# A change to a kernel

A Trainium2 kernel in raw Bass. Each change is traced through the code before it is run; then its result is given, and at the end why.

## The inputs

From the reference program:

~~~python
kernel_name = 'mk_adj_preln_d1_adj_768_d8fa71'
_drawn_inputs = setup_inputs
def setup_inputs(seed: int = 0):
    np.random.seed(seed)
    _w = jnp.asarray
    def _rec_inputs():
        import jax
        import jax.numpy as jnp
        _gk = jax.random.key(seed)
        x = -0.0004039 + 1 * jax.random.normal(jax.random.fold_in(_gk, 1), (128, 64, 768), jnp.float32)
        _w = (1.0 + jnp.arange(64, dtype=jnp.float32)) ** -0.5
        _w = _w / _w.mean()
        _pij = jnp.clip(0.125 * _w[:, None] * _w[None, :], 0.0, 1.0)
        _a = jax.random.uniform(jax.random.fold_in(_gk, 2), (128, 64, 64)) < _pij
        _af = _a.astype(jnp.float32)
        adj = _af
        return x, adj
    x, adj = _rec_inputs()
    def _L0_gnn_setup():
        import jax, jax.numpy as jnp
        import numpy as np
        B, S, H, L = (32, 512, 768, 2)
        def _layer_norm(z, a, b, eps=0.001):
            mu = jnp.mean(z, axis=-1, keepdims=True)
            sigma = jnp.std(z, axis=-1, keepdims=True, ddof=1)
            return (z - mu) / (sigma + eps) * a + b
        key = jax.random.key(seed)
        ks = jax.random.split(key, 6)
        hidden_state = jax.random.normal(ks[0], (B, S, H), dtype=jnp.float32)
        adjacency_matrix = (jax.random.uniform(ks[1], (B, S, S)) < 0.2).astype(jnp.float32)
        W_left = 0.05 * jax.random.normal(ks[2], (L, H, H), dtype=jnp.float32)
        W_right = 0.05 * jax.random.normal(ks[3], (L, H, H), dtype=jnp.float32)
        W_lin = 0.05 * jax.random.normal(ks[4], (L, H, H), dtype=jnp.float32)
        b_lin = jnp.zeros((L, H), dtype=jnp.float32)
        ln_a = jnp.ones((L, H), dtype=jnp.float32)
        ln_b = jnp.zeros((L, H), dtype=jnp.float32)
        return {'hidden_state': hidden_state, 'adjacency_matrix': adjacency_matrix, 'W_left': W_left, 'W_right': W_right, 'W_lin': W_lin, 'b_lin': b_lin, 'ln_a': ln_a, 'ln_b': ln_b}
    _L0_gnn_all = _L0_gnn_setup()
    _L0_gnn_in = {k: v for k, v in _L0_gnn_all.items() if k in ('W_left', 'W_right', 'W_lin', 'b_lin', 'ln_a', 'ln_b', )}
    del _L0_gnn_all
    return {
        "x": x,
        "adj": adj,
        "L0_gnn_W_left": _L0_gnn_in["W_left"],
        "L0_gnn_W_right": _L0_gnn_in["W_right"],
        "L0_gnn_W_lin": _L0_gnn_in["W_lin"],
        "L0_gnn_b_lin": _L0_gnn_in["b_lin"],
        "L0_gnn_ln_a": _L0_gnn_in["ln_a"],
        "L0_gnn_ln_b": _L0_gnn_in["ln_b"],
    }
def setup_inputs(seed=0):
    import zlib
    import numpy as np
    out = dict(_drawn_inputs(seed))
    spreads = {'L0_gnn_b_lin': (0.0, 0.1), 'L0_gnn_ln_a': (1.0, 0.2), 'L0_gnn_ln_b': (0.0, 0.1)}
    factors = {}
    for name, (base, spread) in spreads.items():
        noise = np.random.default_rng([zlib.crc32(name.encode()), seed]).standard_normal(out[name].shape)
        drawn = base * np.exp(spread * noise) if base else spread * noise
        out[name] = jnp.asarray(drawn.astype(out[name].dtype))
    for name, factor in factors.items():
        out[name] = (out[name] * factor).astype(out[name].dtype)
    return out
~~~

## The kernel

This version passes the check below. Parts that the changes do not touch are left out, as marked.

~~~python
from contextlib import ExitStack
import concourse.bass as bass
from concourse import mybir
P = 128
F32 = mybir.dt.float32
F16 = mybir.dt.float16
ALU = mybir.AluOpType
ACT = mybir.ActivationFunctionType
W_SCALE = 2.0 ** 6
ATT_SCALE = 2.0 ** 11
LN_X_EPS = 1e-5
LN_EPS = 1e-3
DEN_EPS = 1e-10
A11, A12, A21, A22, S2, S3, S1, S4 = range(8)
# ... lines 15 to 17 left out
RING = 3
TILES = (0, 2, 1, 3)
def wait(eng, sem, count):
    if isinstance(count, int) and count <= 0:
        return
    eng.wait_ge(sem, count)
def build(nc, x, adj_rows, adj_pairs, w_chunks, b_lin, ln_a, ln_b, out):
    NGROUP, _, GG, S = adj_rows.shape
    H = x.shape[1]
    K = H // P
    HK = K // 2
    HALF = H // 2
    PAIRS = 4
    ROWS = PAIRS * P
    UNITS = 2 * NGROUP
# ... lines 33 to 36 left out
    with ExitStack() as ctx:
        def sb(name, shape, dt=F32):
            return ctx.enter_context(nc.sbuf_tensor(name, shape, dt))
        def sem(name):
            return ctx.enter_context(nc.semaphore(name))
# ... lines 42 to 46 left out
        hops = [sb(f"hop{i}", [P, 8, K, 2 * P], F16) for i in range(2)]
# ... lines 48 to 53 left out
        xr = sb("xr", [P, 2, H])
        ring = sb("ring", [P, RING, 2, HALF], F16)
        z = sb("z", [P, 2, H])
        res = sb("res", [P, 2, H])
        blin_bc = sb("blin_bc", [P, H])
        a_bc = sb("a_bc", [P, H])
        b_bc = sb("b_bc", [P, H])
# ... lines 61 to 64 left out
        att_hi = sb("att_hi", [P, PAIRS, P], F16)
        att_lo = sb("att_lo", [P, PAIRS, P], F16)
# ... lines 67 to 75 left out
        c_bn = sb("c_bn", [P, 2, 2, 6])
        c_mv = sb("c_mv", [P, PAIRS, 2])
        c_sd = sb("c_sd", [P, PAIRS])
        c_den = sb("c_den", [P, PAIRS])
        c_scale = sb("c_scale", [P, PAIRS])
# ... lines 81 to 86 stand in the diff
                raw_of(v_lo[:].rearrange("p a h -> p (a h)").bitcast(F32))]
               + [raw_of(hop_flat[:, 2 * H * i:2 * H * (i + 1)]) for i in range(4)])
        W_SLOT = (0, 1, 2, 3, 4, 5, 6, 0, 1) + (0, 1, 2, 0, 0, 5, 6, 0, 1)
        W_TURN = [W_SLOT[:c + 1].count(W_SLOT[c]) for c in range(2 * WCH)]
        W_BEFORE = [max([b for b in range(c) if W_SLOT[b] == W_SLOT[c]], default=-1) for c in range(2 * WCH)]
        mask_flat = mask[:].rearrange("p g r -> p (g r)")
        m_flat = [m_hi[:].rearrange("p b o s r -> p (b o s r)"), m_lo[:].rearrange("p b o s r -> p (b o s r)")]
# ... lines 94 to 106 stand in the diff
        ps_s = ctx.enter_context(nc.psum_tensor("ps_s", [P, GG, S], F32))
        ps_c = ctx.enter_context(nc.psum_tensor("ps_c", [P, 2, 512], F32))
        s_p = {i: sem(f"p{i}_done") for i in range(1, 8)}
# ... lines 110 to 123 left out
        s_v11 = sem("v_c11_done")
        s_v22 = sem("v_c22_done")
        s_v12 = sem("v_c12_done")
        s_v21 = sem("v_c21_done")
# ... lines 128 to 130 left out
        s_um = sem("um_done")
# ... lines 132 to 141 left out
        s_c_bn = sem("c_bn_done")
# ... lines 143 to 146 left out
        s_z1 = sem("z_times_a_done")
        s_z2 = sem("z_affine_done")
        s_final = sem("final_done")
# ... lines 150 to 156 left out
        s_lo = sem("h_lo_done")
# ... lines 158 to 164 left out
        s_op = [sem(f"operand_in{o}") for o in range(8)]
        s_x_in = [sem(f"x_in{t}") for t in range(2)]
        s_x_first = [sem(f"x_first_in{t}") for t in range(2)]
# ... lines 168 to 173 stand in the diff
        s_ab = sem("ab_in")
        def all_units(unit):
            for n in range(UNITS):
                unit(n, n // NGROUP, n % 2)
        def is_unit(n, which):
            return n == which
        def has_before(n):
            return not is_unit(n, 0)
        def has_next(n):
            return not is_unit(n, UNITS - 1)
        def next_layer(n, layer):
            return 1 if is_unit(n, NGROUP - 1) else layer
        def before_layer(n, layer):
# ... lines 187 to 194 stand in the diff
                     18: (17, 0), 20: (17, 1)}}
        W_ORDER = [CHUNKS[n][slot] for n in sorted(CHUNKS) for slot in sorted(CHUNKS[n])]
        def w_count(c, step):
# ... lines 198 to 200 left out
        def chunk_at(n, slot):
            return CHUNKS.get(n, {}).get(slot)
        def chunk_home(c, step, which):
            c %= WCH
            t = which[0] if c < K else which[1]
            at = slice(c * P, (c + 1) * P) if c < K else slice((c - K) * P, (c - K + 1) * P)
            return t[:, STEPS[step], :, at].rearrange("p a k c -> p (a k) c")
# ... lines 208 to 210 left out
        def piece_at(rows, i):
# ... lines 212 to 220 left out
        def piece_ring(r, i):
            if r < 2:
                return first_ring[2 * i + r]
            return ring[:, i % RING]
        def sum_count(r, i):
            k = {S1: 0, S3: 1, S2: 2, S4: 3}[i]
# ... lines 227 to 235 left out
        def v_at(j, c):
            return j + (2 if c in (21, 22) else 0), slice((1 - c % 2) * HALF, (2 - c % 2) * HALF)
        def m_at(t, c):
            return t[:, 0 if c in (11, 12) else 1, :, 1 - c % 2, :]
        def slot_of(c):
# ... lines 241 to 248 stand in the diff
            def load_chunk(c):
                if W_BEFORE[c] >= 0:
                    sp.wait_ge(s_w_lo, w_count(W_BEFORE[c], 3))
                for s in range(2):
                    sp.dma_start(raw[W_SLOT[c]][:, s], w_chunks[c, :, s]).then_inc(s_w_in[W_SLOT[c]], 16)
            def load_rows(n, layer, j):
                r = 2 * (n + 1) + j
                sp.wait_ge(s_lo, 8 * r)
                if layer == 1:
                    sp.sem_inc(s_carrier, 1)
                g = n + 1 - layer * NGROUP
                if layer == 1:
                    for i in range(2):
                        sp.wait_ge(s_out[i], 32 * (g + 1))
                src = h1 if layer else x
                for t in range(2):
                    sp.dma_start(xr[:, t, :], src[bass.ds(g * ROWS + (j + 2 * t) * P, P), :]).then_inc(s_x_in[t], 16)
            def transpose(n, r, i):
                sp.wait_ge(s_lo, piece_count(r, i))
                sp.sem_inc(s_carrier, 1)
                if (r == 2 and i in (A11, A21, S2, S1)) or (r == 2 * NGROUP + 2 and i in (S2, S1)):
                    if r == 2:
                        sp.wait_ge(s_w_lo, w_count({A11: 3, A21: 4, S2: 5, S1: 6}[i], 3))
                    else:
                        sp.wait_ge(s_w_lo, w_count({S2: 14, S1: 15}[i], 3))
                    sp.sem_inc(s_carrier, 1)
                buf, j = (0, r) if r < 2 else (place["buf"], place["pair"])
                sp.dma_start_transpose(hop[buf][i][:, :, j * P:(j + 1) * P],
                                       piece_ring(r, i).rearrange("p a f -> p (a f)")).then_inc(s_op[i], 16)
            place = {}
            def load_adj(n, layer):
                g = n - layer * NGROUP
                wait(sp, s_v_lo, 8 * (n - 1) + 7)
                if n == 0:
                    sp.wait_ge(s_op[S1], 32)
                sp.dma_start(mask[:], adj_rows[g]).then_inc(s_adj_in, 16)
                wait(sp, s_att, n)
                sp.dma_start(adj_e[:], adj_pairs[g]).then_inc(s_adje_in, 16)
            def load_res(n, i):
# ... lines 288 to 296 stand in the diff
                    sp.wait_ge(s_z2, c + 1)
# ... lines 298 to 304 stand in the diff
                nl = next_layer(n, layer)
                r = 2 * (n + 1)
                ends, begins = is_unit(n, NGROUP - 1), is_unit(n, NGROUP)
                if begins:
                    sp.wait_ge(s_p[7], 5 * n)
                    load_chunk(14)
                    sp.wait_ge(s_p[3], 5 * n)
                    load_chunk(15)
                if has_next(n):
                    place["buf"] = 1 - par
                    load_rows(n, nl, 0)
                if first:
# ... lines 317 to 324 stand in the diff
                    load_chunk(16)
                    sp.wait_ge(s_v12, 2 * NGROUP)
                    sp.dma_start(blin_bc[:], b_lin[1:2, :].broadcast_to([P, H])).then_inc(s_blin, 16)
                if before == 1:
                    load_res(n - 1, 0)
                    load_res(n - 1, 1)
                if ends:
                    load_chunk(9)
                if has_next(n):
                    if has_before(n):
                        sp.wait_ge(s_p[4], 5 * n)
                        sp.sem_inc(s_carrier, 1)
                    place["pair"] = 0
                    for i in (A11, A12, A21, A22):
# ... lines 339 to 364 left out
                if begins:
                    sp.wait_ge(s_z2, 4 * NGROUP)
                    sp.dma_start(a_bc[:], ln_a[1:2, :].broadcast_to([P, H])).then_inc(s_ab, 16)
                    sp.dma_start(b_bc[:], ln_b[1:2, :].broadcast_to([P, H])).then_inc(s_ab, 16)
                if ends:
                    load_chunk(12)
                if has_next(n):
                    place["pair"] = 1
                    for i in (A11, A12, A21, A22):
                        transpose(n, r + 1, i)
                    for i in (S2, S3, S1, S4):
# ... lines 376 to 378 left out
            for t in range(2):
                sp.dma_start(xr[:, t, :], x[2 * t * P:(2 * t + 1) * P, :]).then_inc(s_x_in[t], 16)
            for t in range(2):
# ... lines 382 to 388 stand in the diff
            load_chunk(3)
            for r in range(2):
                transpose(0, r, A22)
            for i in (S2, S3, S1, S4, A21):
                for r in range(2):
                    transpose(0, r, i)
# ... lines 395 to 408 stand in the diff
        def _(pool):
            steps = [0]
# ... lines 411 to 414 left out
            def weight_sums(c, half):
# ... lines 416 to 420 left out
                nc.gpsimd.tensor_tensor(b11, b12, b11, ALU.subtract).then_inc(s_wt, 1)
                nc.gpsimd.tensor_tensor(b12, b22, b12, ALU.subtract).then_inc(s_wt, 1)
                pool.wait_ge(s_w_lo, w_count(c, 1))
                pool.wait_ge(s_wt, 4 * c + 2)
                nc.gpsimd.tensor_tensor(b22, b22, b11, ALU.subtract).then_inc(s_wt, 1)
                pool.wait_ge(s_wt, 4 * c + 3)
                nc.gpsimd.tensor_tensor(b21, b21, b22, ALU.subtract).then_inc(s_wt, 1)
# ... lines 428 to 432 left out
            def h_lo(r, i):
                pool.wait_ge(s_hi, piece_count(r, i))
                to = piece_ring(r, i)
                nc.gpsimd.tensor_tensor(to[:, 1, :], piece_at(pair_rows(r), i), to[:, 0, :], ALU.subtract
                                        ).then_inc(s_lo, 1)
            def h_sum(r, i):
                rows = pair_rows(r)
# ... lines 440 to 445 left out
                elif i == S2:
                    pool.wait_ge(s_sum, sum_count(r, S1))
# ... lines 448 to 454 left out
            def c_pow(n, i):
                pool.wait_ge(s_c_mv, 4 * n + i + 1)
                nc.gpsimd.tensor_tensor(c_sd[:, i:i + 1], c_mv[:, i, 1:2], half_pow[:], ALU.pow).then_inc(s_c_sd, 1)
# ... lines 458 to 461 left out
            def unit(n, layer, par):
                before, nl, r = has_before(n), next_layer(n, layer), 2 * (n + 1)
                place["pair"] = 0
                def chunk(slot):
                    at = chunk_at(n, slot)
# ... lines 467 to 476 left out
                for slot in (5, 6):
                    chunk(slot)
                if has_next(n):
                    h_lo(r, A11)
                for slot in (7, 8):
                    chunk(slot)
# ... lines 483 to 486 left out
                if has_next(n):
                    h_lo(r, A21)
                    h_lo(r, A22)
                    for i in (S1, S3, S2, S4):
# ... lines 491 to 497 stand in the diff
                chunk(14)
                if has_next(n):
                    h_lo(r, S3)
# ... lines 501 to 507 stand in the diff
                for slot in (18, 19, 20):
                    chunk(slot)
# ... lines 510 to 516 left out
                if has_next(n):
                    h_lo(r + 1, A21)
                    h_lo(r + 1, A22)
                    for i in (S1, S3, S2, S4):
# ... lines 521 to 542 left out
            pool.wait_ge(s_lo, 4)
# ... lines 544 to 551 left out
        def _(act):
            def weight_hi(c, half):
                for step in (2 * half, 2 * half + 1):
                    if step == 0:
                        act.wait_ge(s_w_in[W_SLOT[c]], 32 * W_TURN[c])
                        if c >= WCH:
                            own = c - WCH
                            job = 5 * (NGROUP - 1) + (own // 2 if own < K else 4)
                            act.wait_ge(s_p[4], job + 1)
# ... lines 561 to 565 left out
            def relu(r, t, layer):
                rows = pair_rows(r)[:, t, :]
                if layer == 0:
                    q = 2 * place["pair"] + t
                    act.wait_ge(s_x_bias, 2 * r + t + 1)
                    nc.scalar.activation(rows, rows, ACT.Relu, scale=x_scale[:, q:q + 1], bias=x_bias[:, q:q + 1]
                                         ).then_inc(s_relu, 1)
                else:
                    act.wait_ge(s_x_in[t], 16 * r)
                    nc.scalar.activation(rows, rows, ACT.Relu).then_inc(s_relu, 1)
# ... lines 576 to 585 stand in the diff
                    act.wait_ge(s_op[(S1, S4, S3)[i]], 16 * r)
                if i in (A11, A12, A21, A22):
                    act.wait_ge(s_relu, 2 * r + (1 if i in (A11, A12) else 2))
# ... lines 589 to 591 left out
            def t1(n, par, i):
                if i == 0:
                    wait(act, s_v_lo, v_count(n - 1, 1, 11) if has_before(n) else 0)
                else:
                    act.wait_ge(s_m_lo, m_count(3 * n + i - 1, 11))
                act.wait_ge(s_p[1], 5 * n + i + 1)
                nc.scalar.activation(stage[:, 0, :], ps_a[:, (par + i) % 2, :], ACT.Copy, scale=INV).then_inc(s_t1, 1)
            def u2(n, par, i):
                if i == 0:
                    wait(act, s_v_lo, v_count(n - 1, 1, 21) if has_before(n) else 0)
                else:
                    act.wait_ge(s_m_lo, m_count(3 * n + i - 1, 21))
                act.wait_ge(s_p[6], 5 * n + i + 1)
                nc.scalar.activation(stage[:, 1, :], ps_a[:, (par + i) % 2, :], ACT.Copy, scale=INV).then_inc(s_u2, 1)
            def u4(n, par, i):
                if i == 0:
                    wait(act, s_v_lo, v_count(n - 1, 1, 22) if has_before(n) else 0)
                else:
                    act.wait_ge(s_m_lo, m_count(3 * n + i - 1, 22))
                act.wait_ge(s_p[5], 5 * n + i + 1)
                nc.scalar.activation(stage[:, 2, :], ps_a[:, (par + i) % 2, :], ACT.Copy, scale=INV).then_inc(s_u4, 1)
            def m_high(n, par, i, c):
                job = 3 * n + i
                if c == 11:
                    wait(act, s_s, job)
# ... lines 617 to 621 left out
                if c == 12:
                    act.wait_ge(s_p[3], 5 * n + i + 1)
# ... lines 624 to 627 left out
            def v_high(n, j, c):
                if (j, c) == (0, 11):
                    wait(act, s_av, 4 * n)
                    act.wait_ge(s_v11, 2 * n + 1)
                elif c == 11:
                    act.wait_ge(s_v11, 2 * n + j + 1)
                elif c == 22:
                    act.wait_ge(s_v22, 2 * n + j + 1)
                elif c == 21:
                    act.wait_ge(s_v21, 2 * n + j + 1)
                else:
                    act.wait_ge(s_v12, 2 * n + j + 1)
                tile, cols = v_at(j, c)
                src = mask_flat[:, 0:HALF] if c == 12 else stage[:, slot_of(c), 0:HALF]
                nc.scalar.activation(v_hi[:, tile, cols], src, ACT.Copy).then_inc(s_v_hi, 1)
            def softmax(n):
                wait(act, s_att_lo, 2 * n)
                act.wait_ge(s_um, n + 1)
# ... lines 646 to 649 left out
            def unit(n, layer, par):
                before, prep, nl, r = has_before(n), has_next(n), next_layer(n, layer), 2 * (n + 1)
                def chunk(slot):
                    at = chunk_at(n, slot)
# ... lines 654 to 777 left out
        def _(dve):
# ... lines 779 to 784 left out
            def first_lo(r, i):
                dve.wait_ge(s_hi, piece_count(r, i))
                to = piece_ring(r, i)
                nc.vector.tensor_tensor(to[:, 1, :], piece_at(pair_rows(r), i), to[:, 0, :], ALU.subtract
                                        ).then_inc(s_lo, 1)
            place = {}
            def first_sum(i):
# ... lines 792 to 794 left out
                nc.vector.tensor_tensor(piece_at(z, i), piece_at(z, a), piece_at(z, b),
                                        ALU.add if i == S1 else ALU.subtract).then_inc(s_sum_first, 1)
            def x_stats(r, t):
                q = 2 * place["pair"] + t
                rows = pair_rows(r)[:, t, :]
# ... lines 800 to 803 left out
                for i in range(2):
                    nc.vector.bn_stats(x_bn[:, q, i, :], rows[:, i * HALF:(i + 1) * HALF]).then_inc(s_x_bn, 1)
# ... lines 806 to 811 left out
            def x_shift(r, t):
                q = 2 * place["pair"] + t
                dve.wait_ge(s_x_scale, 2 * r + t + 1)
                nc.vector.scalar_tensor_tensor(x_bias[:, q:q + 1], x_mv[:, q, 0:1], -1.0, x_scale[:, q:q + 1],
                                               ALU.mult, ALU.mult).then_inc(s_x_bias, 1)
            def c11(n, i):
                dve.wait_ge(s_p[2], 5 * n + i + 1)
# ... lines 819 to 821 left out
            def c22(n, par, i):
                dve.wait_ge(s_p[7], 5 * n + i + 1)
                dve.wait_ge(s_u4, 3 * n + i + 1)
                nc.vector.scalar_tensor_tensor(stage[:, 2, :], ps_b[:, (par + i) % 2, :], INV, stage[:, 2, :],
                                               ALU.mult, ALU.add).then_inc(s_c22, 1)
            def c21(n, par, i):
                dve.wait_ge(s_p[4], 5 * n + i + 1)
                dve.wait_ge(s_u2, 3 * n + i + 1)
                nc.vector.scalar_tensor_tensor(stage[:, 1, :], ps_b[:, (par + i) % 2, :], INV, stage[:, 1, :],
                                               ALU.mult, ALU.add).then_inc(s_c21, 1)
            def m_low(n, par, i, c):
                dve.wait_ge(s_m_hi, m_count(3 * n + i, c))
                if c == 12:
                    nc.vector.scalar_tensor_tensor(m_at(m_lo, 12), m_part(ps_a[:, (par + i) % 2, :]), INV,
                                                   m_at(m_hi, 12), ALU.mult, ALU.subtract).then_inc(s_m_lo, 1)
                else:
                    nc.vector.tensor_tensor(m_at(m_lo, c), m_part(stage[:, slot_of(c), :]), m_at(m_hi, c),
                                            ALU.subtract).then_inc(s_m_lo, 1)
            def v_t1(n, par, j):
                if n in (0, NGROUP) and j == 0:
                    dve.wait_ge(s_blin, 16 if n == 0 else 32)
# ... lines 843 to 846 left out
                dve.wait_ge(s_p[1], 5 * n + 4 + j)
                nc.vector.scalar_tensor_tensor(stage[:, 0, 0:HALF], ps_a[:, (par + 3 + j) % 2, 0:HALF], INV,
                                               blin_bc[:, 0:HALF], ALU.mult, ALU.add).then_inc(s_vt1, 1)
            def v_u2(n, par, j):
# ... lines 851 to 854 left out
                dve.wait_ge(s_p[6], 5 * n + 4 + j)
                nc.vector.scalar_tensor_tensor(stage[:, 1, 0:HALF], ps_a[:, (par + 3 + j) % 2, 0:HALF], INV,
                                               blin_bc[:, 0:HALF], ALU.mult, ALU.add).then_inc(s_vu2, 1)
            def v_u4(n, par, j):
                if j == 0:
                    dve.wait_ge(s_m_lo, m_count(3 * n + 2, 22))
                else:
                    dve.wait_ge(s_v_lo, v_count(n, 0, 22))
                dve.wait_ge(s_p[5], 5 * n + 4 + j)
                nc.vector.scalar_tensor_tensor(stage[:, 2, 0:HALF], ps_a[:, (par + 3 + j) % 2, 0:HALF], INV,
                                               blin_bc[:, HALF:H], ALU.mult, ALU.add).then_inc(s_vu4, 1)
            def v_c11(n, j):
                dve.wait_ge(s_p[2], 5 * n + 4 + j)
                dve.wait_ge(s_vt1, 2 * n + j + 1)
                nc.vector.scalar_tensor_tensor(stage[:, 0, 0:HALF], ps_d[:, 0:HALF], INV, stage[:, 0, 0:HALF],
                                               ALU.mult, ALU.add).then_inc(s_v11, 1)
            def v_c22(n, par, j):
                dve.wait_ge(s_p[7], 5 * n + 4 + j)
                dve.wait_ge(s_vu4, 2 * n + j + 1)
                nc.vector.scalar_tensor_tensor(stage[:, 2, 0:HALF], ps_b[:, (par + 3 + j) % 2, 0:HALF], INV,
                                               stage[:, 2, 0:HALF], ALU.mult, ALU.add).then_inc(s_v22, 1)
            def v_c12(n, par, j):
# ... lines 877 to 880 left out
                dve.wait_ge(s_p[3], 5 * n + 4 + j)
                nc.vector.scalar_tensor_tensor(mask_flat[:, 0:HALF], ps_a[:, (par + 3 + j) % 2, 0:HALF], INV,
                                               blin_bc[:, HALF:H], ALU.mult, ALU.add).then_inc(s_v12, 1)
            def v_c21(n, par, j):
                dve.wait_ge(s_p[4], 5 * n + 4 + j)
                dve.wait_ge(s_vu2, 2 * n + j + 1)
                nc.vector.scalar_tensor_tensor(stage[:, 1, 0:HALF], ps_b[:, (par + 3 + j) % 2, 0:HALF], INV,
                                               stage[:, 1, 0:HALF], ALU.mult, ALU.add).then_inc(s_v21, 1)
            def v_low(n, j, c):
                dve.wait_ge(s_v_hi, v_count(n, j, c))
                tile, cols = v_at(j, c)
# ... lines 892 to 894 left out
            def masked(n):
                dve.wait_ge(s_mask, n + 1)
                dve.wait_ge(s_s, 3 * n + 3)
                nc.vector.tensor_tensor(mask[:], ps_s[:], mask[:], ALU.mult).then_inc(s_um, 1)
            def shifted(n):
                for s in range(2):
                    at = slice(s * S, (s + 1) * S)
                    dve.wait_ge(s_shift, 2 * n + 1 + s)
                    nc.vector.tensor_tensor(e_t[at, :, :], mask[at, s::2, :], e_t[at, :, :], ALU.add).then_inc(s_u, 1)
            def edges(n):
                dve.wait_ge(s_adje_in, 16 * n + 16)
                dve.wait_ge(s_exp, n + 1)
                nc.vector.tensor_tensor(e_t[:], e_t[:], adj_e[:], ALU.mult).then_inc(s_e, 1)
            def attention(n):
                dve.wait_ge(s_den, n + 1)
                nc.vector.tensor_scalar(den[:], ps_c[:, 0, 0:PAIRS * S].rearrange("p (a b) -> p a b", b=S),
                                        DEN_EPS, None, ALU.add).then_inc(s_den_rd, 1)
                dve.wait_ge(s_den_rd, n + 1)
                nc.vector.reciprocal(den[:], den[:]).then_inc(s_recip, 1)
                dve.wait_ge(s_recip, n + 1)
                nc.vector.scalar_tensor_tensor(e_t[:], e_t[:], ATT_SCALE, den[:], ALU.mult, ALU.mult
                                               ).then_inc(s_att, 1)
                wait(dve, s_av, 4 * n)
                dve.wait_ge(s_att, n + 1)
                for s in range(2):
                    at = slice(s * S, (s + 1) * S)
                    nc.vector.tensor_copy(att_hi[at, :, at], e_t[at, :, :]).then_inc(s_att_hi, 1)
                for s in range(2):
                    at = slice(s * S, (s + 1) * S)
# ... lines 924 to 953 stand in the diff
                nc.vector.tensor_scalar(c_den[:, i:i + 1], c_sd[:, i:i + 1], STD_FIX, LN_EPS * ATT_SCALE,
                                        ALU.mult, ALU.add).then_inc(s_c_den, 1)
                dve.wait_ge(s_c_den, c + 1)
# ... lines 957 to 971 stand in the diff
                bl, bpar = before_layer(n, layer), 1 - par
                stats = prep and nl == 0
                def chunk(slot):
                    at = chunk_at(n, slot)
                    if at:
                        weight_lo(*at)
                place["pair"] = 0
                if before:
                    v_u4(n - 1, bpar, 1)
                    v_c22(n - 1, bpar, 1)
                    attention(n - 1)
# ... lines 983 to 995 left out
                if stats:
                    x_stats(r, 0)
# ... lines 998 to 1005 stand in the diff
                c22(n, par, 0)
                if before:
                    c_affine(n - 1, 0)
                m_low(n, par, 0, 22)
                if before:
                    c_final(n - 1, bl, 0)
# ... lines 1012 to 1019 stand in the diff
                if before:
                    c_affine(n - 1, 1)
                    c_final(n - 1, bl, 1)
                c11(n, 1)
# ... lines 1024 to 1033 stand in the diff
                    c_final(n - 1, bl, 2)
                chunk(12)
                chunk(13)
                m_low(n, par, 1, 11)
                c22(n, par, 1)
# ... lines 1039 to 1046 stand in the diff
                    c_affine(n - 1, 3)
                    c_final(n - 1, bl, 3)
                chunk(16)
# ... lines 1050 to 1071 left out
                c21(n, par, 2)
                v_low(n, 0, 11)
                m_low(n, par, 2, 21)
# ... lines 1075 to 1083 stand in the diff
                v_t1(n, par, 1)
                chunk(29)
                v_c12(n, par, 0)
# ... lines 1087 to 1104 left out
            for r in range(2):
                for i in (A11, A12, A21, A22):
# ... lines 1107 to 1109 left out
            dve.wait_ge(s_lo, 8)
            for i in (S1, S3, S2, S4):
# ... lines 1112 to 1115 left out
            for i in (S3, S1):
                for r in range(2):
                    first_lo(r, i)
            weight_lo(1, 1)
            for r in range(2):
# ... lines 1121 to 1139 stand in the diff
                if i == 0:
                    pe.wait_ge(s_op[OPERAND[pr]], 32 * (n + 1))
                return hop[par][OPERAND[pr]]
            def bank_of(par, k, pr):
                if pr == 2:
                    return ps_d[:]
                return (ps_b if pr in (7, 4) else ps_a)[:, (par + k) % 2, :]
            def m_passes(n, par, i, pr):
                h, bank, w = operand(n, par, i, pr), bank_of(par, i, pr), WEIGHT[pr]
                fresh = pr in (1, 2, 7)
                for oo in range(2):
                    at = slice((2 * i + oo) * P, (2 * i + oo + 1) * P)
                    to = bank[:, oo * 2 * P:(oo + 1) * 2 * P]
                    for k in range(HK):
                        nc.tensor.matmul(to, w_hi[:, w, k, at], h[:, k, :], start=(fresh and oo == 0 and k == 0),
# ... lines 1155 to 1159 left out
                ins.then_inc(s_p[pr], 1)
            def v_passes(n, par, j, pr):
                h, w = hop[par][OPERAND[pr]], WEIGHT[pr]
                to = bank_of(par, 3 + j, pr)[:, 0:HALF]
                at = slice(j * P, (j + 1) * P)
# ... lines 1165 to 1172 left out
                ins.then_inc(s_p[pr], 1)
            def weights_in(n, job, step):
                if n in (0, NGROUP):
                    chunks = (2 * job, 2 * job + 1) if job < 3 else (K, K + 1, K + 2)
                    pe.wait_ge(s_w_lo, w_count_of([c + n // NGROUP * WCH for c in chunks], step))
            def m_p1(n, par, i):
                weights_in(n, i, 0)
                if i < 2:
                    wait(pe, s_v12, 2 * n - 1 + i)
# ... lines 1182 to 1184 left out
            def m_p2(n, par, i):
                if i == 0:
                    wait(pe, s_v11, 2 * n)
# ... lines 1188 to 1194 left out
            def m_p7(n, par, i):
                if i < 2:
                    wait(pe, s_v21, 2 * n - 1 + i)
# ... lines 1198 to 1214 left out
            def v_p2(n, par, j):
                if j == 0:
                    pe.wait_ge(s_c11, 3 * n + 3)
                else:
                    pe.wait_ge(s_v11, 2 * n + 1)
# ... lines 1220 to 1237 left out
            def scores(n, par, i):
                pe.wait_ge(s_m_lo, 4 * (3 * n + i) + 4)
                if i == 0:
                    wait(pe, s_um, n)
                for oo in range(2):
                    o = 2 * i + oo
                    for blk in range(2):
                        h = hop[par][((A11, A12), (A21, A22))[blk][o // HK]]
                        for q in range(4):
                            hi = m_hi[:, blk, oo * 4 + q, :, :].rearrange("p s r -> p (s r)")
                            lo = m_lo[:, blk, oo * 4 + q, :, :].rearrange("p s r -> p (s r)")
                            at = slice(q * S, (q + 1) * S)
                            to = ps_s[:, blk * 4 + q, :]
                            nc.tensor.matmul(to, hi, h[:, o % HK, at], start=(o == 0 and blk == 0 and q == 0),
                                             stop=False, skip_group_check=True)
                            nc.tensor.matmul(to, hi, h[:, HK + o % HK, at], start=False, stop=False,
                                             skip_group_check=True)
# ... lines 1255 to 1268 stand in the diff
                ins.then_inc(s_av, 1)
# ... lines 1270 to 1276 stand in the diff
                pe.wait_ge(s_e, n + 1)
                wait(pe, s_z1, 4 * n)
                nc.tensor.matmul(ps_c[:, 0, 0:PAIRS * S], block_ones[:], e_t[:].rearrange("p a b -> p (a b)"),
                                 start=True, stop=True).then_inc(s_den, 1)
            def unit(n, layer, par):
# ... lines 1282 to 1324 left out
                v_p6(n, par, 1)
                v_p7(n, par, 1)
                v_p5(n, par, 1)
# ... lines 1328 to 1343 stand in the diff
    from concourse.bass_utils import run_bass_kernel_spmd
    x = np.asarray(inputs["x"])
    adj = np.asarray(inputs["adj"])
    B, S, H = x.shape
    rows = np.ascontiguousarray(x.reshape(B * S, H))
    P = 128
    L, K = inputs["L0_gnn_W_lin"].shape[0], H // 128
    chunks = []
    for layer in range(L):
        left, right, lin = (np.asarray(inputs[f"L0_gnn_{n}"])[layer].T.reshape(K, P, H)
# ... lines 1354 to 1356 left out
        for o in range(K // 2):
            chunks.append(np.stack([lin[:, :, o * P:(o + 1) * P], lin[:, :, H // 2 + o * P:H // 2 + (o + 1) * P]]))
    w_chunks = np.ascontiguousarray(np.stack(chunks).transpose(0, 3, 1, 2, 4))
    GG = 8
# ... lines 1361 to 1378 left out
~~~

## The check

Each version is built for the chip and then run in the instruction-level simulator with its race detector on. The run must end, and the outputs must be finite and agree with the reference within bounds. A version can fail by a data race, a semaphore race, a deadlock, NaN or inf, wrong values, a read of memory that it has not written, or a refusal by the build. The simulator fills memory that was never written with NaN and refuses most reads of bytes that still belong to an earlier tile. The race detector takes semaphore waits and drains, with what follows from them, as order. Queue order serves between TensorE's matmuls and transposes, except in the row-tile case below; on another engine it does not order a compute instruction's write after an earlier compute instruction's read, whatever the distance. It also counts as data races, when nothing orders them, two engines on one PSUM bank and 32-partition quadrant, reads included; two matmuls from different row tiles of one tiling mode into one bank and quadrant; and two Pool instructions in which different Q7 cores both read or both write the same 16 partitions, the cores being counted from each operand's start partition. A wait on an engine's compute instruction covers its earlier compute instructions. Most reads of SBUF or PSUM bytes last written under another tensor's name are refused, padding included.

## Change 1, to the kernel above

~~~diff
--- before.py
+++ after.py
@@ -81,6 +81,7 @@
         carrier = sb("carrier", [P, 1])
         def raw_of(t):
             return t.rearrange("p (s k c) -> p s k c", s=2, k=K)
+        last_res = hops[0][:].rearrange("p o k r -> p (o k r)").bitcast(F32)
         hop_flat = hops[1][:].rearrange("p o k r -> p (o k r)").bitcast(F32)
         raw = ([raw_of(res[:].rearrange("p a h -> p (a h)")),
                 raw_of(v_hi[:].rearrange("p a h -> p (a h)").bitcast(F32)),
@@ -94,13 +95,13 @@
         stage_flat = stage[:].rearrange("p a n -> p (a n)").bitcast(F16)
         def pieces_of(t):
             return t.rearrange("p (a f) -> p a f", a=2)
-        bc_flat = [a_bc[:].bitcast(F16), b_bc[:].bitcast(F16)]
+        bc_flat = [a_bc[:].bitcast(F16), b_bc[:].bitcast(F16), blin_bc[:].bitcast(F16)]
         first_ring = [pieces_of(t) for t in (
             m_flat[0][:, 0:H], m_flat[0][:, H:2 * H], m_flat[1][:, 0:H], m_flat[1][:, H:2 * H],
             bc_flat[0][:, 0:H], bc_flat[0][:, H:2 * H], bc_flat[1][:, 0:H], bc_flat[1][:, H:2 * H],
             stage_flat[:, 1024:1024 + H], stage_flat[:, 2048:2048 + H])]
         first_ring += [ring[:, 0], ring[:, 1], ring[:, 2], pieces_of(mask_flat.bitcast(F16)[:, 0:H]),
-                       ring[:, 0], ring[:, 1]]
+                       pieces_of(bc_flat[2][:, 0:H]), pieces_of(bc_flat[2][:, H:2 * H])]
         ps_a = ctx.enter_context(nc.psum_tensor("ps_a", [P, 2, 512], F32))
         ps_b = ctx.enter_context(nc.psum_tensor("ps_b", [P, 2, 512], F32))
         ps_d = ctx.enter_context(nc.psum_tensor("ps_d", [P, 512], F32))
@@ -168,6 +169,7 @@
         s_adj_in = sem("adj_in")
         s_adje_in = sem("adj_e_in")
         s_res_in = [sem(f"res_in{t}") for t in range(2)]
+        s_last_res = [sem(f"last_res_in{t}") for t in range(2)]
         s_out = [sem(f"rows_stored{t}") for t in range(2)]
         s_w_in = [sem(f"w_in{t}") for t in range(7)]
         s_blin = sem("blin_in")
@@ -187,8 +189,8 @@
             return 0 if is_unit(n, NGROUP) else layer
         CHUNKS = {
             -1: {0: (0, 0), 1: (1, 0), 2: (0, 1), 3: (1, 1)},
-            0: {0: (2, 0), 1: (3, 0), 2: (2, 1), 3: (3, 1), 7: (4, 0), 8: (5, 0), 9: (4, 1), 10: (5, 1),
-                13: (6, 0), 14: (7, 0), 16: (6, 1), 17: (7, 1), 18: (8, 0), 20: (8, 1)},
+            0: {0: (2, 0), 3: (3, 0), 6: (2, 1), 7: (3, 1), 8: (4, 0), 10: (5, 0), 12: (4, 1), 13: (5, 1),
+                15: (6, 0), 16: (7, 0), 17: (6, 1), 18: (7, 1), 19: (8, 0), 21: (8, 1)},
             NGROUP - 1: {13: (9, 0), 15: (9, 1), 17: (10, 0), 19: (10, 1), 20: (11, 0), 22: (11, 1),
                          25: (12, 0), 30: (12, 1), 33: (13, 0)},
             NGROUP: {0: (13, 1), 3: (14, 0), 6: (14, 1), 8: (15, 0), 11: (15, 1), 12: (16, 0), 14: (16, 1),
@@ -241,8 +243,18 @@
             return {11: 0, 21: 1, 22: 2}[c]
         def m_part(t):
             return t.rearrange("p (g r) -> p g r", r=S)
-        def last_banks(i):
-            return (ps_c, ps_a, ps_b, ps_c)[i]
+        def context_banks(n, i):
+            if not is_unit(n, UNITS - 1) or i in (0, 2):
+                return [ps_c[:, h, 0:HALF] for h in range(2)]
+            if i == 1:
+                return [ps_s[:].rearrange("p g r -> p (g r)")[:, 0:HALF], ps_d[:, 0:HALF]]
+            return [ps_a[:, 0, 0:HALF], ps_b[:, 0, 0:HALF]]
+        def rows_of(n, i):
+            return xr[:, i % 2, :] if is_unit(n, UNITS - 1) and i >= 2 else z[:, i % 2, :]
+        def res_of(n, i):
+            if is_unit(n, UNITS - 1) and i >= 2:
+                return last_res[:, (i - 2) * H:(i - 1) * H]
+            return res[:, i % 2, :]
         block = ctx.enter_context(nc.Block())
         @block.sync
         def _(sp):
@@ -288,9 +300,12 @@
                 c = 4 * (n - NGROUP) + i
                 if is_unit(n, NGROUP) and i < 2:
                     sp.wait_ge(s_w_lo, w_count(16, 3))
-                wait(sp, s_final, c - 1)
-                sp.dma_start(res[:, i % 2, :], x[bass.ds((n - NGROUP) * ROWS + TILES[i] * P, P), :]
-                             ).then_inc(s_res_in[i % 2], 16)
+                if is_unit(n, UNITS - 1) and i >= 2:
+                    sp.wait_ge(s_p[4], 5 * n)
+                else:
+                    wait(sp, s_final, c - 1)
+                sp.dma_start(res_of(n, i), x[bass.ds((n - NGROUP) * ROWS + TILES[i] * P, P), :]
+                             ).then_inc((s_last_res if is_unit(n, UNITS - 1) and i >= 2 else s_res_in)[i % 2], 16)
             def store(n, layer, i):
                 c = 4 * n + i
                 if layer == 0:
@@ -298,7 +313,7 @@
                 else:
                     sp.wait_ge(s_final, c - 4 * NGROUP + 1)
                 dst = out if layer else h1
-                sp.dma_start(dst[bass.ds((n - layer * NGROUP) * ROWS + TILES[i] * P, P), :], z[:, i % 2, :]
+                sp.dma_start(dst[bass.ds((n - layer * NGROUP) * ROWS + TILES[i] * P, P), :], rows_of(n, i)
                              ).then_inc(s_out[i % 2], 16)
             def unit(n, layer, par):
                 before, first = before_layer(n, layer), is_unit(n, 0)
@@ -317,8 +332,9 @@
                     load_chunk(7)
                 load_adj(n, layer)
                 if first:
-                    for i in (A21, A22):
+                    for i in (S4, A21, A22):
                         sp.wait_ge(s_op[i], 32)
+                    sp.dma_start(blin_bc[:], b_lin[0:1, :].broadcast_to([P, H])).then_inc(s_blin, 16)
                     sp.dma_start(a_bc[:], ln_a[0:1, :].broadcast_to([P, H])).then_inc(s_ab, 16)
                     sp.dma_start(b_bc[:], ln_b[0:1, :].broadcast_to([P, H])).then_inc(s_ab, 16)
                 if begins:
@@ -382,7 +398,6 @@
                 sp.dma_start(z[:, t, :], x[(2 * t + 1) * P:(2 * t + 2) * P, :]).then_inc(s_x_first[t], 16)
             for c in range(3):
                 load_chunk(c)
-            sp.dma_start(blin_bc[:], b_lin[0:1, :].broadcast_to([P, H])).then_inc(s_blin, 16)
             for r in range(2):
                 for i in (A11, A12):
                     transpose(0, r, i)
@@ -395,14 +410,10 @@
                 if i in (S2, S3, S1):
                     load_chunk({S2: 4, S3: 5, S1: 6}[i])
             all_units(unit)
-            load_res(UNITS - 1, 0)
-            load_res(UNITS - 1, 1)
-            store(UNITS - 1, 1, 0)
-            load_res(UNITS - 1, 2)
-            store(UNITS - 1, 1, 1)
-            load_res(UNITS - 1, 3)
-            store(UNITS - 1, 1, 2)
-            store(UNITS - 1, 1, 3)
+            for i in range(4):
+                load_res(UNITS - 1, i)
+            for i in range(4):
+                store(UNITS - 1, 1, i)
             for i in range(2):
                 sp.wait_ge(s_out[i], 32 * UNITS)
         @block.gpsimd
@@ -491,7 +502,7 @@
                         h_sum(r, i)
                 if before:
                     c_pow(n - 1, 2)
-                for slot in (11, 12, 13):
+                for slot in (10, 11, 12, 13):
                     chunk(slot)
                 if has_next(n):
                     h_lo(r, S2)
@@ -501,7 +512,7 @@
                     h_lo(r, S1)
                 if before:
                     c_pow(n - 1, 3)
-                for slot in (16, 17):
+                for slot in (15, 16, 17):
                     chunk(slot)
                 if has_next(n):
                     h_lo(r, S4)
@@ -576,10 +587,9 @@
             def h_hi(r, i):
                 first = r < 2
                 if first:
-                    if i == S4:
-                        act.wait_ge(s_op[S3], 32)
+                    pass
                 elif r == 2 and i < RING:
-                    act.wait_ge(s_op[(S4, S4, S1)[i]], 32)
+                    act.wait_ge(s_op[(S3, S3, S1)[i]], 32)
                 elif i >= RING:
                     act.wait_ge(s_op[i - RING], 16 * (r + 1))
                 else:
@@ -924,30 +934,40 @@
                     dve.wait_ge(s_att_hi, 2 * n + 1 + s)
                     nc.vector.tensor_tensor(att_lo[at, :, at], e_t[at, :, :], att_hi[at, :, at],
                                             ALU.subtract).then_inc(s_att_lo, 1)
-            def c_stats(n, i, banks):
+            def c_stats(n, i):
                 c = 4 * n + i
                 dve.wait_ge(s_av, c + 1)
                 for h in range(2):
-                    nc.vector.bn_stats(c_bn[:, i % 2, h, :], banks[:, h, 0:HALF]).then_inc(s_c_bn, 1)
+                    nc.vector.bn_stats(c_bn[:, i % 2, h, :], context_banks(n, i)[h]).then_inc(s_c_bn, 1)
                 dve.wait_ge(s_c_bn, 2 * c + 2)
                 nc.vector.memset(carrier[:], 0.0)
                 nc.vector.bn_aggr(c_mv[:, i, :], c_bn[:, i % 2, :, :].rearrange("p a b -> p (a b)")
                                   ).then_inc(s_c_mv, 1)
-            def c_center(n, i, banks):
+            def c_center(n, i):
                 c = 4 * n + i
-                rows = z[:, i % 2, :].rearrange("p (a f) -> p a f", a=2)
+                rows = rows_of(n, i)
                 if n in (0, NGROUP) and i == 0:
                     dve.wait_ge(s_ab, 32 if n == 0 else 64)
-                if i >= 2:
+                if is_unit(n, UNITS - 1) and i >= 2:
+                    dve.wait_ge(s_lo, 16 * UNITS)
+                elif i >= 2:
                     dve.wait_ge(s_out[i % 2], 32 * n + 16)
                 else:
                     wait(dve, s_out[i % 2], 32 * n)
                 if is_unit(n, 0) and i < 2:
                     dve.wait_ge(s_lo, 16)
                 dve.wait_ge(s_c_mv, c + 1)
-                nc.vector.scalar_tensor_tensor(rows, banks[:, :, 0:HALF], c_mv[:, i, 0:1],
-                                               a_bc[:].rearrange("p (a f) -> p a f", a=2), ALU.subtract, ALU.mult
-                                               ).then_inc(s_z1, 1)
+                if is_unit(n, UNITS - 1) and i % 2:
+                    at = slice(0, HALF)
+                    nc.vector.scalar_tensor_tensor(rows[:, at], context_banks(n, i)[0], c_mv[:, i, 0:1], a_bc[:, at],
+                                                   ALU.subtract, ALU.mult)
+                    at = slice(HALF, H)
+                    nc.vector.scalar_tensor_tensor(rows[:, at], context_banks(n, i)[1], c_mv[:, i, 0:1], a_bc[:, at],
+                                                   ALU.subtract, ALU.mult).then_inc(s_z1, 1)
+                else:
+                    nc.vector.scalar_tensor_tensor(rows.rearrange("p (a f) -> p a f", a=2), ps_c[:, :, 0:HALF],
+                                                   c_mv[:, i, 0:1], a_bc[:].rearrange("p (a f) -> p a f", a=2),
+                                                   ALU.subtract, ALU.mult).then_inc(s_z1, 1)
             def c_affine(n, i):
                 c = 4 * n + i
                 dve.wait_ge(s_c_sd, c + 1)
@@ -957,15 +977,18 @@
                 nc.vector.reciprocal(c_scale[:, i:i + 1], c_den[:, i:i + 1]).then_inc(s_c_scale, 1)
                 dve.wait_ge(s_z1, c + 1)
                 dve.wait_ge(s_c_scale, c + 1)
-                nc.vector.scalar_tensor_tensor(z[:, i % 2, :], z[:, i % 2, :], c_scale[:, i:i + 1], b_bc[:],
+                nc.vector.scalar_tensor_tensor(rows_of(n, i), rows_of(n, i), c_scale[:, i:i + 1], b_bc[:],
                                                ALU.mult, ALU.add).then_inc(s_z2, 1)
             def c_final(n, layer, i):
                 if layer == 0:
                     return
                 c = 4 * n + i
-                dve.wait_ge(s_res_in[i % 2], 32 * (n - NGROUP) + 16 * (i // 2) + 16)
+                if is_unit(n, UNITS - 1) and i >= 2:
+                    dve.wait_ge(s_last_res[i % 2], 16)
+                else:
+                    dve.wait_ge(s_res_in[i % 2], 32 * (n - NGROUP) + 16 * (i // 2) + 16)
                 dve.wait_ge(s_z2, c + 1)
-                nc.vector.scalar_tensor_tensor(z[:, i % 2, :], z[:, i % 2, :], 0.0, res[:, i % 2, :], ALU.max, ALU.add
+                nc.vector.scalar_tensor_tensor(rows_of(n, i), rows_of(n, i), 0.0, res_of(n, i), ALU.max, ALU.add
                                                ).then_inc(s_final, 1)
             def unit(n, layer, par):
                 before, prep, nl, r = has_before(n), has_next(n), next_layer(n, layer), 2 * (n + 1)
@@ -998,8 +1021,8 @@
                     x_stats(r, 1)
                 chunk(5)
                 if before:
-                    c_stats(n - 1, 0, ps_c)
-                    c_center(n - 1, 0, ps_c)
+                    c_stats(n - 1, 0)
+                    c_center(n - 1, 0)
                 if stats:
                     x_shift(r, 0)
                     x_shift(r, 1)
@@ -1012,8 +1035,8 @@
                 chunk(6)
                 chunk(7)
                 if before:
-                    c_stats(n - 1, 1, ps_c)
-                    c_center(n - 1, 1, ps_c)
+                    c_stats(n - 1, 1)
+                    c_center(n - 1, 1)
                 chunk(8)
                 m_low(n, par, 0, 12)
                 chunk(9)
@@ -1024,10 +1047,10 @@
                 c21(n, par, 0)
                 chunk(10)
                 if before:
-                    c_stats(n - 1, 2, ps_c)
+                    c_stats(n - 1, 2)
                 m_low(n, par, 0, 21)
                 if before:
-                    c_center(n - 1, 2, ps_c)
+                    c_center(n - 1, 2)
                 chunk(11)
                 if before:
                     c_affine(n - 1, 2)
@@ -1039,8 +1062,8 @@
                 m_low(n, par, 1, 22)
                 chunk(14)
                 if before:
-                    c_stats(n - 1, 3, ps_c)
-                    c_center(n - 1, 3, ps_c)
+                    c_stats(n - 1, 3)
+                    c_center(n - 1, 3)
                 chunk(15)
                 m_low(n, par, 1, 12)
                 if before:
@@ -1075,9 +1098,9 @@
                 v_u2(n, par, 0)
                 chunk(25)
                 masked(n)
+                v_u4(n, par, 0)
                 shifted(n)
                 chunk(26)
-                v_u4(n, par, 0)
                 v_c22(n, par, 0)
                 edges(n)
                 v_low(n, 0, 22)
@@ -1121,19 +1144,30 @@
                 first_lo(r, S4)
             all_units(unit)
             n, par = UNITS - 1, 1
+            attention(n)
             v_u4(n, par, 1)
             v_c22(n, par, 1)
-            attention(n)
+            c_stats(n, 0)
             v_low(n, 1, 22)
+            c_center(n, 0)
             v_c12(n, par, 1)
+            c_stats(n, 1)
             v_low(n, 1, 12)
             v_c21(n, par, 1)
+            c_center(n, 1)
             v_low(n, 1, 21)
-            for i in range(4):
-                c_stats(n, i, last_banks(i))
-                c_center(n, i, last_banks(i))
-                c_affine(n, i)
-                c_final(n, 1, i)
+            c_affine(n, 0)
+            c_final(n, 1, 0)
+            c_affine(n, 1)
+            c_stats(n, 2)
+            c_center(n, 2)
+            c_final(n, 1, 1)
+            c_stats(n, 3)
+            c_center(n, 3)
+            c_affine(n, 2)
+            c_final(n, 1, 2)
+            c_affine(n, 3)
+            c_final(n, 1, 3)
         @block.tensor
         def _(pe):
             def operand(n, par, i, pr):
@@ -1255,14 +1289,14 @@
                             ins = nc.tensor.matmul(to, lo, h[:, o % HK, at], start=False, stop=(o == K - 1),
                                                    skip_group_check=True)
                 ins.then_inc(s_s, 1)
-            def context(n, i, banks):
+            def context(n, i):
                 if i == 0:
                     pe.wait_ge(s_den_rd, n + 1)
                     pe.wait_ge(s_att_lo, 2 * n + 2)
                 pe.wait_ge(s_v_lo, 8 * n + (3, 5, 7, 8)[i])
                 t = TILES[i]
                 for h in range(2):
-                    to, cols = banks[:, h, 0:HALF], slice(h * HALF, (h + 1) * HALF)
+                    to, cols = context_banks(n, i)[h], slice(h * HALF, (h + 1) * HALF)
                     nc.tensor.matmul(to, att_hi[:, t, :], v_hi[:, t, cols], start=True, stop=False)
                     nc.tensor.matmul(to, att_hi[:, t, :], v_lo[:, t, cols], start=False, stop=False)
                     ins = nc.tensor.matmul(to, att_lo[:, t, :], v_hi[:, t, cols], start=False, stop=True)
@@ -1270,7 +1304,7 @@
             def next_context(n, i):
                 if has_before(n):
                     wait(pe, s_z1, 4 * (n - 1) + i)
-                    context(n - 1, i, ps_c)
+                    context(n - 1, i)
             def sums(n):
                 if n == 0:
                     pe.wait_ge(s_setup, 8)
@@ -1328,16 +1362,18 @@
             pe.wait_ge(s_clear, 2)
             all_units(unit)
             n, par = UNITS - 1, 1
+            pe.wait_ge(s_z1, 4 * n)
+            context(n, 0)
+            pe.wait_ge(s_um, n + 1)
+            pe.wait_ge(s_v11, 2 * n + 2)
+            context(n, 1)
             v_p3(n, par, 1)
             v_p4(n, par, 1)
-            pe.wait_ge(s_z1, 4 * n)
-            context(n, 0, last_banks(0))
-            pe.wait_ge(s_v12, 2 * n + 2)
-            context(n, 1, last_banks(1))
-            pe.wait_ge(s_v21, 2 * n + 2)
-            context(n, 2, last_banks(2))
             pe.wait_ge(s_z1, 4 * n + 1)
-            context(n, 3, last_banks(3))
+            context(n, 2)
+            pe.wait_ge(s_v12, 2 * n + 1)
+            pe.wait_ge(s_v21, 2 * n + 1)
+            context(n, 3)
 def kernel(**inputs):
     import numpy as np
     import concourse.bacc as bacc
~~~

### Trace

1. Hunks in order.
 - `last_res`: a float view of `hops[0]`.
 - `bc_flat` gains `blin_bc`. The last two `first_ring` entries (S4, r=0 and 1) move from `ring[:, 0]`, `ring[:, 1]` to the halves of `blin_bc`.
 - New semaphores `s_last_res`.
 - Unit 0 of `CHUNKS` is renumbered.
 - `context_banks`, `rows_of` and `res_of` replace `last_banks`.
 - SP: `load_res`, `store`, a later first bias load, a reordered tail.
 - Pool: `chunk(10)` and `chunk(15)` added.
 - ACT: the S4 wait is dropped and the r=2 ring waits name S3, S3, S1.
 - DVE: `c_*` helpers rewritten, `v_u4(n, par, 0)` ahead of `shifted`, tail reordered.
 - PE: `context` takes `context_banks`, tail reordered.

2. `blin_bc` as a piece home. `[P, H]` float is 1536 halves, so `[0:H]` and `[H:2*H]` are two `[P, 2, 384]` pieces, at indices 14 and 15 = 2*7+r, which is S4. ACT and `first_lo` write them and the S4 transposes read them. Could the bias DMA overwrite a piece still being read? It now follows `for i in (S4, A21, A22): sp.wait_ge(s_op[i], 32)`. Two transposes at 16 give 32, and r=2's S4 transpose is issued by SP only after this wait, so it cannot fill the count. Readers enter through `dve.wait_ge(s_blin, 16 if n == 0 else 32)` in `v_t1`. Closed.

3. The dropped ACT wait. S4 no longer shares `ring[:, 0]` with S3 r=0 or `ring[:, 1]` with S3 r=1, so `pass` has nothing to guard. For r=2, A11 takes ring 0 (last S3 r=0), A12 ring 1 (last S3 r=1), A21 ring 2 (last S1 r=0). `s_op[(S3, S3, S1)[i]], 32` names those tenants.

4. Renumbered chunks. The old order is (2,0),(3,0),(2,1),(3,1),(4,0),(5,0),(4,1),(5,1),(6,0),(7,0),(6,1),(7,1),(8,0),(8,1). The new one, by slots 0,3,6,7,8,10,12,13,15,16,17,18,19,21, is the same sequence, so `W_ORDER` and every `w_count` keep their values.

5. Does Pool meet each chunk exactly once? The printed Pool loops used to skip 10 and 15, which held (5,1), (9,1) and other second halves. Pool's four sums per chunk, with `4 * c + 2`, show no half branch in the printed lines, so presumably one half does nothing. First halves now sit at 0, 3, 8, 10, 15, 16, 19, and 10 and 15 are added. Lines 467 to 476 and 483 to 486 are left out, so an earlier call of 10 there cannot be excluded by print, though the old skipping pattern fits.

6. Can the later chunks deadlock against r=2? A11's transpose needs chunk 3 step 3, now slot 7; Pool's A22 piece needs A11's transpose, and Pool supplied chunk 3 at slot 3. A21's transpose needs chunk 4, slot 12, whose Pool half is slot 8; Pool's S3 piece, which reuses ring 2, comes after `chunk(14)`. S2's needs chunk 5, slot 13, with Pool's half at slot 10; Pool's S4 piece comes after slot 17. S1's needs chunk 6, slot 17, with Pool's half at 15. No cycle on the printed engines; ACT's order is left out.

7. Chunk 8 lives in `v_hi` as raw data and now ends at slot 21. The first `v_high` waits `s_v11`, which a DVE instruction issues; whether `chunk(21)` precedes it lies in 1050 to 1071, left out. Slot 25 stands well after `v_low(n, 0, 11)`, so a place before is plausible but unprinted.

8. `v_u4(n, par, 0)` ahead of `shifted`. It waits m_lo for 22 and `s_p[5] >= 5n+4`, and its bias is already in through `v_t1`. A cycle would need p5 to depend on `s_u`; the printed waits show no such link, and `edges` already followed `v_u4`, so the PE's `s_e` wait adds nothing.

9. PSUM in the last unit, n = UNITS-1, par = 1. j=0 results use index (1+3)%2 = 0 of `ps_a` and `ps_b`, j=1 results index 1.
 - Context 0, `ps_c`: z1 >= 4n covers unit n-1's last centering, and `s_den_rd` covers the denominator read.
 - Context 1, `ps_s` and `ps_d`: `s_um >= n+1` covers `masked`, the printed reader of `ps_s`; `s_v11 >= 2n+2` covers `v_c11(n, 1)`.
 - Context 2, `ps_c`: z1 >= 4n+1 covers tile 0's centering and the earlier statistics.
 - Context 3, `ps_a[:, 0]` and `ps_b[:, 0]`: `s_v12 >= 2n+1` and `s_v21 >= 2n+1` are the last j=0 readers, while j=1 readers are in the other banks.
 The Trainium skill's PSUM page makes any two engines on one bank and quadrant a collision, reads included; these waits order every printed pair. `ps_s` is 8*64*4 = 2 KiB, one bank, and 384 floats fit.

10. Tail liveness. DVE's `attention` needs `sums`, already issued in the unit. It releases context 0 (v_lo 8n+3) and context 1 (8n+5), both met in the unit since the tail contributes only three lows. DVE then runs `v_u4`, `v_c22`, `c_stats(n, 0)`, low 6 and `c_center(n, 0)`. PE runs v_p3 and v_p4 for j=1, so `v_c12` and `v_c21` proceed. Lows 7 and 8 release contexts 2 and 3, and only then does DVE wait av 4n+3 and 4n+4. No circular wait.

11. Same-engine hazards on DVE. `c_stats(n, 2)` rewrites `c_bn[:, 0]` after the aggregation read it: `c_center(n, 0)` waited `s_c_mv >= 4n+1`. Every `c_stats` has a centering between it and the next, so `carrier` is ordered too. The split centering has two writes to different halves, and the second's `s_z1` covers the first, as the affine needs.

12. `xr` as rows for tiles 2 and 3. `s_lo >= 16 * UNITS` is 8 pieces by 2*UNITS pairs, the final low; each low waits on its high and Pool's sums precede. No later `load_rows` exists. Stores on one `s_out` may now overlap, but the only remaining wait is the full `32 * UNITS`.

13. `last_res`: 2H = 1536 floats of 6144 available. Reuse of buffer 0 needs unit n-1 finished, and `s_p[4] >= 5n` counts all five p4 jobs of that unit, v_p4 j=1 being the last printed pass; the tensor page says matmuls complete in order. The name is the same tensor, written by DMA before `s_last_res >= 16`. `s_res_in` keeps 32*(n-NGROUP)+16 for tiles 0 and 1.

14. Weighing. No printed line yields a race or a cycle. The riskiest new access is the residual DMA into `hops[0]`, closed by `sp.wait_ge(s_p[4], 5 * n)`; the remaining doubt is unprinted slot placement on ACT and DVE. The forecast is that the version passes.

Verdict before the run: it passes the check (chance of passing: 79 in 100).

### Result

The version passed the check. It also gave the right result on a Trainium2 chip.

## Why change 1 passed

A near version failed with a semaphore race:

~~~text
SemaphoreRace: DVE (I-16151) waits for semaphore $176 res_in0 >= 496, which can be met by SP (I-2504) (incremented it to 496) and also by SP (I-2508) (incremented it to 512): on hardware the wait may pass after either.
~~~

From that version to this one:

~~~diff
--- before.py
+++ after.py
@@ -170,4 +170,5 @@
         s_adje_in = sem("adj_e_in")
         s_res_in = [sem(f"res_in{t}") for t in range(2)]
+        s_last_res = [sem(f"last_res_in{t}") for t in range(2)]
         s_out = [sem(f"rows_stored{t}") for t in range(2)]
         s_w_in = [sem(f"w_in{t}") for t in range(7)]
@@ -305,5 +306,5 @@
                     wait(sp, s_final, c - 1)
                 sp.dma_start(res_of(n, i), x[bass.ds((n - NGROUP) * ROWS + TILES[i] * P, P), :]
-                             ).then_inc(s_res_in[i % 2], 16)
+                             ).then_inc((s_last_res if is_unit(n, UNITS - 1) and i >= 2 else s_res_in)[i % 2], 16)
             def store(n, layer, i):
                 c = 4 * n + i
@@ -983,5 +984,8 @@
                     return
                 c = 4 * n + i
-                dve.wait_ge(s_res_in[i % 2], 32 * (n - NGROUP) + 16 * (i // 2) + 16)
+                if is_unit(n, UNITS - 1) and i >= 2:
+                    dve.wait_ge(s_last_res[i % 2], 16)
+                else:
+                    dve.wait_ge(s_res_in[i % 2], 32 * (n - NGROUP) + 16 * (i // 2) + 16)
                 dve.wait_ge(s_z2, c + 1)
                 nc.vector.scalar_tensor_tensor(rows_of(n, i), rows_of(n, i), 0.0, res_of(n, i), ALU.max, ALU.add
~~~

The riskiest place is the tail's `for i in range(4): load_res(UNITS - 1, i)`. Tiles 2 and 3 no longer wait on `s_final`; they wait only on `s_p[4]`, so the load of tile 2 can be in flight together with that of tile 0, and tile 3 with tile 1.

`.then_inc((s_last_res if is_unit(n, UNITS - 1) and i >= 2 else s_res_in)[i % 2], 16)` keeps each pair on separate semaphores, and `dve.wait_ge(s_last_res[i % 2], 16)` takes the matching count.

The near version put all four loads on `s_res_in`. With 8192 rows and 512 per group there are 16 groups, so tile 0 of the last unit waits for 32*15+16 = 496, and tile 2 brings the count to 512. The message names exactly these: SP I-2504 to 496 and I-2508 to 512, either able to meet DVE I-16151's wait. Tile 1 with tile 3 likely has the same fault; the message names only `res_in0`.

In the kernel before the change, tile 2's load waited for `s_final` of tile 0, which follows that tile's own wait, so one load per semaphore was outstanding. The rule is in the message, and the Trainium skill's DMA page agrees: two DMAs in flight sharing a semaphore can fill each other's count, so it gives each in-flight slot its own.

The trace in hindsight. Step 5 has a slip that changes nothing: in the old `CHUNKS`, slot 10 held only (5, 1) and slot 15 only (9, 1), with no other second halves. Step 13 comes nearest to the deciding point: it has tiles 2 and 3 counted by `s_last_res >= 16` and `s_res_in` kept for tiles 0 and 1, but it never asks why one semaphore would not do once the `s_final` wait is gone. Steps 9 and 10 recount correctly: banks of index 0 for j=0, thresholds 3, 5, 7, 8 against five lows in the unit and three in the tail.

Steps 5, 6, 7 and 8 rest partly on left-out lines: Pool's half rule, ACT's order, the place of `chunk(21)`, and the wait in front of `v_p5`. The pass settles those doubts for the simulator, and the separate chip run gave the right result.

To carry over. When a change moves a DMA load ahead of the wait that kept it behind the consumer of an earlier load, check whether both loads still count on one semaphore; loads in flight together need separate ones where a wait counts only one of them and nothing orders the other's increment after that wait or after the counted increments.
